# A change to a kernel

A Trainium2 kernel in raw Bass. Each change is traced through the code before it is run; then its result is given, and at the end why.

## The inputs

The reference program's inputs, by name, type and shape:

~~~text
x: float32 [4, 512, 512]
ctx_1024: float32 [4, 512, 256]
L0_xattn_in_proj_w: float32 [512, 256]
L0_xattn_conv_w: float32 [512, 1, 4]
L0_xattn_conv_b: float32 [512]
L0_xattn_x_proj_w: float32 [48, 512]
L0_xattn_dt_proj_w: float32 [512, 16]
L0_xattn_dt_proj_b: float32 [512]
L0_xattn_A_log: float32 [512, 16]
L0_xattn_D: float32 [512]
L0_ffn_gate_w: float32 [16, 512]
L0_ffn_sgate_w: float32 [1, 512]
L0_ffn_w13: float32 [16, 704, 512]
L0_ffn_w2: float32 [16, 512, 352]
L0_ffn_shared_gate_up_w: float32 [2816, 512]
L0_ffn_shared_down_w: float32 [512, 1408]
L1_xattn_in_proj_w: float32 [512, 256]
L1_xattn_conv_w: float32 [512, 4]
L1_xattn_conv_b: float32 [512]
L1_xattn_x_proj_w: float32 [48, 512]
L1_xattn_dt_proj_w: float32 [512, 16]
L1_xattn_dt_proj_b: float32 [512]
L1_xattn_A_log: float32 [512, 16]
L1_xattn_D: float32 [512]
L1_ffn_w_gate: float32 [2048, 512]
L1_ffn_w_up: float32 [2048, 512]
L1_ffn_w_down: float32 [512, 2048]
~~~

## The kernel

This version passes the check below. Parts that the changes do not touch are left out, as marked.

~~~python
import concourse.bass as bass
from concourse import mybir
from contextlib import ExitStack
F32 = mybir.dt.float32
F16 = mybir.dt.float16
BF16 = mybir.dt.bfloat16
I32 = mybir.dt.int32
U32 = mybir.dt.uint32
ALU = mybir.AluOpType
ACT = mybir.ActivationFunctionType
AX = mybir.AxisListType
ds = bass.ds
P = 128
B, L, H = 4, 512, 512
T = B * L
TT = T // P
DM = 256
DI, NS, DC, DR = 512, 16, 4, 16
KC = DI // P
HC = KC // 2
# ... lines 21 to 29 left out
NSLOT = NSTEP * P
# ... lines 31 to 38 left out
R = 4
WR = 3
IF = 2048
FC = IF // 512
FK = IF // P
STEPS = 2 * NS
# ... lines 45 to 58 left out
def shared_place(c):
    return (c + SHIFT) % CSH
class Mem:
    def __init__(self, nc, ctx, tag):
        self.nc, self.ctx, self.tag, self.sems = nc, ctx, tag, []
    def sb(self, name, shape, dt=F32):
        return self.ctx.enter_context(self.nc.sbuf_tensor(f"{self.tag}_{name}", shape, dt))
    def ps(self, name, shape, dt=F32):
        return self.ctx.enter_context(self.nc.psum_tensor(f"{self.tag}_{name}", shape, dt))
    def sem(self, name):
        self.sems.append(self.ctx.enter_context(self.nc.semaphore(f"{self.tag}_{name}")))
        return self.sems[-1]
    def clear(self):
        with self.nc.Block() as block:
            @block.sync
            def _(sp):
                for s in self.sems:
                    sp.sem_clear(s)
class Ssm:
# ... lines 78 to 84 stand in the diff
        self.w_up = m.sb("w_up", [P, DI])
        self.cw = m.sb("cw", [P, KC, DC])
        self.cb = m.sb("cb", [P, KC])
        self.db = m.sb("db", [P, KC])
        self.alog = m.sb("alog", [P, KC, NS])
        self.A = m.sb("A", [P, KC, NS])
        self.Dv = m.sb("Dv", [P, KC])
        self.ident = m.sb("ident", [P, P])
        self.U = m.sb("U", [P, dbl, KC, L])
        self.dlt = m.sb("dlt", [P, dbl, KC, L])
# ... lines 95 to 101 stand in the diff
            self.diagD = m.sb("diagD", [P, KC, P])
        if not alone:
            self.acc = self.hs[:, 0:2, :, :].rearrange("p a b t -> p (a b) t")
            self.tmp = self.hs[:, 2:4, :, :].rearrange("p a b t -> p (a b) t")
        else:
            self.acc = m.sb("acc", [P, KC, L])[:]
# ... lines 108 to 114 stand in the diff
        self.cx_in = m.sem("cx_in")
        self.a_exp = m.sem("a_exp")
        self.a_neg = m.sem("a_neg")
        self.diag_rdy = m.sem("diag_rdy")
        self.in_rdy = m.sem("in_rdy")
        self.conv_a = m.sem("conv_a")
        self.conv_v = m.sem("conv_v")
        self.u_rdy = m.sem("u_rdy")
        self.xp_rdy = m.sem("xp_rdy")
        self.dts_rdy = m.sem("dts_rdy")
        self.bc_split = m.sem("bc_split")
        self.dtz_rdy = m.sem("dtz_rdy")
        self.ar_rdy = m.sem("ar_rdy")
        self.e_rdy = m.sem("e_rdy")
        self.t_rdy = m.sem("t_rdy")
        self.q_rdy = m.sem("q_rdy")
        self.ln_rdy = m.sem("ln_rdy")
        self.d_step = m.sem("d_step")
# ... lines 133 to 138 stand in the diff
        self.prod_done = m.sem("prod_done")
        self.acc_done = m.sem("acc_done")
        self.sum_done = m.sem("sum_done")
        self.y_init = m.sem("y_init")
        self.y_out = m.sem("y_out")
# ... lines 144 to 150 stand in the diff
                         (self.cw[:], d[f"cw{l}"].rearrange("(k p) n -> p k n", p=P)),
                         (self.cb[:], d[f"cb{l}"]), (self.db[:], d[f"db{l}"]), (self.Dv[:], d[f"D{l}"]),
                         (self.alog[:], d[f"alog{l}"].rearrange("(k p) n -> p k n", p=P))]:
            sp.dma_start(dst, src).then_inc(self.loaded, 16)
    def load_ctx(self, sp, b):
        if b:
            sp.wait_ge(self.in_rdy, KC * b)
        sp.dma_start(self.cx[:], self.d["ctxT"].rearrange("(k p) n -> p k n", p=P)[:, :, b * L:(b + 1) * L])\
          .then_inc(self.cx_in, 16)
    def store_y(self, sp, y_ssm, b):
        if self.alone:
            sp.wait_ge(self.y_out, 2 * b + 2)
        else:
            sp.wait_ge(self.acc_done, (b + 1) * STEPS + R)
        sp.dma_start(y_ssm[b * L:(b + 1) * L, :].rearrange("(k p) n -> p k n", p=P),
                     self.U[:, b % self.dbl, :, :]).then_inc(self.y_dram, 16)
    def pe_start(self, pe):
        if self.alone:
            pe.sem_inc(self.sum_done, R)
        pe.wait_ge(self.loaded, 160)
    def pe_in(self, pe, b, c):
        nc, g = self.nc, b * KC + c
        pe.wait_ge(self.cx_in, 16 * (b + 1))
        if c >= 2:
            pe.wait_ge(self.conv_v, 3 * (g - 1))
        elif b:
            pe.wait_ge(self.ar_rdy, b * KC)
            if not self.alone:
                pe.wait_ge(self.scan_done, b * STEPS + self.ring)
        for k in range(2):
            mm = nc.tensor.matmul(self.pw[c % 2][:], self.w_in[:, k, c * P:(c + 1) * P], self.cx[:, k, :],
                                  start=(k == 0), stop=(k == 1))
        mm.then_inc(self.in_rdy, 1)
    def pe_x(self, pe, b, chunks=range(KC)):
        pe.wait_ge(self.u_rdy, b + 1)
        for c in chunks:
            mm = self.nc.tensor.matmul(self.pw[0][0:96 + DR, :], self.w_x[:, c, :], self.U[:, b % self.dbl, c, :],
                                       start=(c == 0), stop=(c == KC - 1))
        if c == KC - 1:
            mm.then_inc(self.xp_rdy, 1)
    def pe_dt(self, pe, b, c):
# ... lines 192 to 197 stand in the diff
                              self.low[96:96 + DR, :], start=True, stop=True).then_inc(self.dtz_rdy, 1)
    def pe_spread_b(self, pe, b, s, n):
        pe.wait_ge(self.bu_done, s + 1)
        if not self.alone:
            pe.wait_ge(self.c_evac, s + 1)
# ... lines 203 to 212 stand in the diff
        if 2 * b + half > 0:
            pe.wait_ge(self.y_out, 2 * b + half)
        for k in range(HC):
            mm = self.nc.tensor.matmul(self.pY[k][:], self.diagD[:, half * HC + k, :],
                                       self.U[:, b % self.dbl, half * HC + k, :],
                                       start=True, stop=False, skip_group_check=True)
        mm.then_inc(self.y_init, 1)
    def pe_sum(self, pe, s, j, last=False):
        pe.wait_ge(self.prod_done, s + 1 + R)
        for k in range(HC):
            mm = self.nc.tensor.matmul(self.pY[k][:], self.ident[:], self.hs[:, j, k, :],
                                       start=False, stop=last, skip_group_check=True)
        mm.then_inc(self.sum_done, 1)
    def act_start(self, act):
        nc = self.nc
        act.wait_ge(self.loaded, 160)
# ... lines 229 to 235 stand in the diff
        act.wait_ge(self.in_rdy, b * KC + c + 1)
        if b:
            act.wait_ge(self.d_step, self.d_count(b, 0))
            if not self.alone:
                act.wait_ge(self.acc_done, b * STEPS + R)
        self.nc.scalar.activation(self.acc[:, c, :], self.pw[c % 2][:], ACT.Identity,
                                  bias=self.cb[:, c:c + 1], scale=self.cw[:, c, DC - 1:DC]).then_inc(self.conv_a, 1)
    def act_u(self, act, b):
        act.wait_ge(self.conv_v, 3 * KC * (b + 1))
        if b >= self.dbl:
            act.wait_ge(self.y_dram, 16 * (b - self.dbl + 1))
        self.nc.scalar.activation(self.U[:, b % self.dbl, :, :], self.acc, ACT.Silu).then_inc(self.u_rdy, 1)
# ... lines 248 to 253 stand in the diff
        act.wait_ge(self.dtz_rdy, b * KC + c + 1)
        nc.scalar.activation(self.acc[:, c, :], self.pw[(c + 1) % 2][:], ACT.Abs, bias=self.db[:, c:c + 1])
        nc.scalar.activation(self.dlt[:, b % self.dbl, c, :], self.pw[(c + 1) % 2][:], ACT.Relu,
                             bias=self.db[:, c:c + 1]).then_inc(self.ar_rdy, 1)
    def act_e(self, act, b, h):
        act.wait_ge(self.ar_rdy, b * KC + (h + 1) * HC)
        own = self.acc[:, h * HC:(h + 1) * HC, :]
        self.nc.scalar.activation(own, own, ACT.Exp, scale=-1.0).then_inc(self.e_rdy, 1)
    def act_ln(self, act, b, h):
        act.wait_ge(self.q_rdy, 2 * b + h + 1)
        own = self.tmp[:, h * HC:(h + 1) * HC, :]
        self.nc.scalar.activation(own, own, ACT.Ln, bias=1.0).then_inc(self.ln_rdy, 1)
    def act_c(self, act, s, j):
        act.wait_ge(self.c_rdy, s + 1)
        act.wait_ge(self.prod_done, s + 1)
        self.nc.scalar.copy(self.Cs[:, j, :], self.pC[:]).then_inc(self.c_evac, 1)
    def act_exp(self, act, b, half, s, n, j):
        nc, q = self.nc, j % self.ring
        act.wait_ge(self.scan_done, s + 1)
        for k in range(HC):
            c = half * HC + k
            ex = nc.scalar.activation(self.dA[:, q, k, 1:L], self.dlt[:, b % self.dbl, c, 1:L], ACT.Exp,
                                      scale=self.A[:, c, ds(n, 1)])
        ex.then_inc(self.exp_rdy, 1)
    def act_y(self, act, b, half):
        act.wait_ge(self.sum_done, (2 * b + half + 1) * NS + R)
        for k in range(HC):
            cp = self.nc.scalar.copy(self.U[:, b % self.dbl, half * HC + k, :], self.pY[k][:])
        cp.then_inc(self.y_out, 1)
    def dve_start(self, dve):
        nc = self.nc
        dve.wait_ge(self.loaded, 160)
        for c in range(KC if self.alone else 0):
            nc.vector.tensor_scalar(self.diagD[:, c, :], self.ident[:], self.Dv[:, c:c + 1], None,
                                    ALU.mult).then_inc(self.diag_rdy, 1)
        nc.vector.memset(self.dA[:, :, :, 0:1], 0.0).then_inc(self.diag_rdy, 1)
        dve.sem_inc(self.bu_done, 1)
        dve.sem_inc(self.scan_done, self.ring)
    def dve_conv(self, dve, b, c):
        g, acc, cw = b * KC + c, self.acc, self.cw
        dve.wait_ge(self.conv_a, g + 1)
        for t in range(1, DC):
            if t > 1:
                dve.wait_ge(self.conv_v, 3 * g + t - 1)
            self.nc.vector.scalar_tensor_tensor(
                out=acc[:, c, t:L], in0=self.pw[c % 2][:, 0:L - t], scalar=cw[:, c, DC - 1 - t:DC - t],
                in1=acc[:, c, t:L], op0=ALU.mult, op1=ALU.add).then_inc(self.conv_v, 1)
    def dve_split(self, dve, b):
        V, q, part, rest, ps = self.nc.vector, 5 * b, self.bc3[:, b % self.dbl, :], self.low[64:96, :], self.pw[0]
        dve.wait_ge(self.xp_rdy, b + 1)
        V.tensor_copy(part, ps[0:96, :]).then_inc(self.bc_split, 1)
        dve.wait_ge(self.bc_split, q + 1)
        V.tensor_tensor(rest, ps[64:96, :], part[64:96, :], ALU.subtract).then_inc(self.bc_split, 1)
        V.tensor_tensor(part[32:64, :], ps[32:64, :], part[32:64, :], ALU.subtract).then_inc(self.bc_split, 1)
        dve.wait_ge(self.bc_split, q + 3)
        V.tensor_copy(part[64:96, :], rest).then_inc(self.bc_split, 1)
        dve.wait_ge(self.bc_split, q + 4)
        V.tensor_tensor(part[64:96, :], rest, part[64:96, :], ALU.subtract).then_inc(self.bc_split, 1)
    def dve_t(self, dve, b, h):
        V, e, t = self.nc.vector, self.acc[:, h * HC:(h + 1) * HC, :], self.tmp[:, h * HC:(h + 1) * HC, :]
# ... lines 314 to 317 left out
    def dve_delta(self, dve, b, h):
        V, own = self.nc.vector, slice(h * HC, (h + 1) * HC)
# ... lines 320 to 325 left out
    def dve_du(self, dve, b, h):
        V, own = self.nc.vector, slice(h * HC, (h + 1) * HC)
        dve.wait_ge(self.d_step, self.d_count(b, h) + 2)
        V.tensor_tensor(self.du[:, b % self.dbl, own, :], self.dlt[:, b % self.dbl, own, :],
                        self.U[:, b % self.dbl, own, :], ALU.mult).then_inc(self.d_step, 1)
# ... lines 331 to 333 left out
    def dve_bu(self, dve, b, half, s):
        dve.wait_ge(self.b_rdy, s + 1)
        dve.wait_ge(self.scan_done, s + self.ring)
        self.nc.vector.tensor_tensor(self.bu[:], self.du[:, b % self.dbl, half * HC:(half + 1) * HC, :],
                                     self.pB[:].unsqueeze(1).to_broadcast([P, HC, L]), ALU.mult).then_inc(self.bu_done, 1)
    def dve_scan(self, dve, s, j):
        q = j % self.ring
        dve.wait_ge(self.sum_done if self.alone else self.acc_done, s + 1)
        dve.wait_ge(self.exp_rdy, s + 1)
        dve.wait_ge(self.bu_done, s + 2)
        self.nc.vector.tensor_tensor_scan(self.hs[:, j, :, :].rearrange("p k t -> p (k t)"),
                                          self.dA[:, q, :, :].rearrange("p k t -> p (k t)"),
                                          self.bu[:].rearrange("p k t -> p (k t)"),
                                          0.0, ALU.mult, ALU.add).then_inc(self.scan_done, 1)
    def dve_step(self, dve, b, half, s, j):
        self.dve_bu(dve, b, half, s)
        self.dve_scan(dve, s, j)
    def pool_start(self, pool):
        pool.sem_inc(self.prod_done, R)
        if not self.alone:
            pool.sem_inc(self.acc_done, R)
    def pool_y_init(self, pool, b):
        U = self.U[:, b % self.dbl, :, :]
        pool.wait_ge(self.d_step, self.d_count(b + 1, 0))
        self.nc.gpsimd.tensor_tensor(U, U, self.Dv[:].unsqueeze(2).to_broadcast([P, KC, L]), ALU.mult)\
            .then_inc(self.y_init, 1)
        pool.wait_ge(self.y_init, b + 1)
    def pool_add(self, pool, b, half, s, j):
        Y = self.U[:, b % self.dbl, half * HC:(half + 1) * HC, :]
        pool.wait_ge(self.prod_done, s + 1 + R)
        pool.wait_ge(self.acc_done, s + R)
# ... lines 365 to 373 stand in the diff
        m = Mem(nc, ctx, "ssm0")
        S = Ssm(nc, m, 0, d, dbl=2, ring=R, alone=True)
        NST = B * STEPS
        NCH = NST // 2
        CW = NEX * WE // NCH
        wst = m.sb("wst", [P, 2, CW])
        whi = m.sb("whi", [P, 2, CW], F16)
        wlo = m.sb("wlo", [P, 2, CW], F16)
        x_in = m.sem("x_in")
        w_in = [m.sem(f"w_in{i}") for i in range(2)]
        hi_rdy = m.sem("hi_rdy")
        ws_rdy = m.sem("ws_rdy")
        lo_rdy = m.sem("lo_rdy")
        w_out = [m.sem(f"w_out{i}") for i in range(2)]
        AT = 25
        LAG = R - 1
        AHEAD = 2
        def cut(w, j):
            return w[:, j * CW:(j + 1) * CW]
        def place(s):
            return s // STEPS, s // NS % 2, s % NS, s % STEPS
        with nc.Block() as block:
            @block.sync
            def _(sp):
                S.load(sp)
                S.load_ctx(sp, 0)
# ... lines 400 to 405 stand in the diff
                    sp.dma_start(cut(d["w_hi"], j), whi[:, k, :]).then_inc(w_out[k], 16)
# ... lines 407 to 412 stand in the diff
                sp.wait_ge(S.y_dram, 16 * B)
            @block.tensor
            def _(pe):
                def prologue(b, at):
                    if at in (0, 1, 4, 5):
                        S.pe_in(pe, b, at if at < 4 else at - 2)
                    if at in (9, 10):
                        S.pe_x(pe, b, range(HC * (at - 9), HC * (at - 8)))
                    if at in (12, 13, 14, 15):
                        S.pe_dt(pe, b, at - 12)
                S.pe_start(pe)
                for at in range(AT):
                    prologue(0, at)
                pe.wait_ge(S.diag_rdy, KC + 1)
                for s in range(NST):
                    b, half, n, at = place(s)
# ... lines 429 to 435 stand in the diff
                        S.pe_sum(pe, s - LAG, (s - LAG) % R, last=(n == LAG - 1))
                    if b + 1 < B:
                        prologue(b + 1, at)
                for s in range(NST, NST + LAG):
                    S.pe_sum(pe, s - LAG, (s - LAG) % R, last=(s == NST + LAG - 1))
            @block.scalar
            def _(act):
                def prologue(b, at):
                    if at in (1, 2, 5, 6):
                        S.act_conv(act, b, at - 1 if at < 5 else at - 3)
                    if at == 7 and b + 1 < B:
                        S.load_ctx(act, b + 1)
                    if at == 8:
                        S.act_u(act, b)
                    if at == 11:
                        S.act_dt(act, b)
                    if at in (13, 14, 15, 16):
                        S.act_z(act, b, at - 13)
                    if at in (17, 18):
# ... lines 455 to 458 left out
                def exp(s):
                    b, half, n, _ = place(s)
                    if n == 0:
                        act.wait_ge(S.d_step, S.d_count(b, half) + 2)
                    S.act_exp(act, b, half, s, n, s % R)
                def high(j):
                    k = j % 2
                    act.wait_ge(w_in[k], 16 * (j // 2) + 16)
                    if j >= 2:
                        act.wait_ge(w_out[k], 32 * (j // 2))
                    nc.scalar.activation(whi[:, k, :], wst[:, k, :], ACT.Copy, scale=WS).then_inc(hi_rdy, 1)
                def scaled(j):
                    k = j % 2
                    act.wait_ge(hi_rdy, j + 1)
                    nc.scalar.activation(wst[:, k, :], wst[:, k, :], ACT.Copy, scale=WS).then_inc(ws_rdy, 1)
                S.act_start(act)
                for at in range(AT):
                    prologue(0, at)
                for s in range(AHEAD):
                    exp(s)
                for s in range(NST):
# ... lines 480 to 486 stand in the diff
                            S.store_y(act, y_ssm, b - 1)
                    if s % 2 == 0:
                        high(s // 2)
                    else:
                        scaled(s // 2)
                    if b + 1 < B:
                        prologue(b + 1, at)
                S.act_y(act, B - 1, 1)
                S.store_y(act, y_ssm, B - 1)
            @block.vector
            def _(dve):
                def prologue(b, at):
                    if at in (2, 3, 6, 7):
                        S.dve_conv(dve, b, at - 2 if at < 6 else at - 4)
                    if at == 11:
                        S.dve_split(dve, b)
                    if at in (18, 19):
                        S.dve_t(dve, b, at - 18)
                    if at in (21, 23):
# ... lines 506 to 511 left out
                for s in range(NST):
                    b, half, n, at = place(s)
                    if n == 0:
                        dve.wait_ge(S.d_step, S.d_count(b, half) + 3)
                    S.dve_step(dve, b, half, s, s % R)
                    if b + 1 < B:
                        prologue(b + 1, at)
            @block.gpsimd
            def _(pool):
                S.pool_start(pool)
                for s in range(NST):
                    S.pool_step(pool, s, s % R)
# ... lines 524 to 531 left out
def gate(nc, l, d, X, y_ssm, r):
    with ExitStack() as ctx:
        m = Mem(nc, ctx, f"gate{l}")
        ident = m.sb("ident", [P, P])
        Y = m.sb("Y", [P, TT, L])
# ... lines 537 to 543 left out
        G = m.sb("G", [P, TT, L])
        xn = m.sb("xn", [P, 4, H])
        wr = m.sb("wr", [P, HK, E + 1])
        pt = [m.ps(f"pt{i}", [P, KC, P]) for i in range(4)]
        pn = [m.ps(f"pn{i}", [P, HK, P]) for i in range(2)]
        plog = m.ps("plog", [P, TT, 32])
        loaded = m.sem("loaded")
        y_in = [m.sem(f"y_in{i}") for i in range(B)]
# ... lines 552 to 567 left out
        with nc.Block() as block:
            @block.sync
            def _(sp):
                sp.dma_start(ident[:], d["ident"]).then_inc(loaded, 16)
# ... lines 572 to 580 left out
            def _(dve):
# ... lines 582 to 590 left out
                nc.vector.scalar_tensor_tensor(out=nmr[:, 0, :], in0=mv[:, :, 0], scalar=-1.0, in1=rstd[:, 0, :],
                                               op0=ALU.mult, op1=ALU.mult).then_inc(ln_rdy, 1)
# ... lines 593 to 606 left out
                def layernorm(b):
# ... lines 608 to 611 left out
                    nc.vector.scalar_tensor_tensor(out=nmr[:, 1, own], in0=r["mv"][:, own, 0], scalar=-1.0,
                                                   in1=rstd[:, 1, own], op0=ALU.mult, op1=ALU.mult).then_inc(ln_rdy, 1)
                    dve.wait_ge(ln_rdy, b + 2)
                    for c in range(KC):
# ... lines 616 to 619 left out
                        nc.vector.tensor_scalar(xn[:, i % 4, :], X[:, i, :], rstd[:, 1, i:i + 1], nmr[:, 1, i:i + 1],
                                                ALU.mult, ALU.add).then_inc(xn_rdy, 1)
                add(0)
                add(1)
                for b in range(B):
                    if l == 0:
                        layernorm(b)
                    if b + 2 < B:
                        add(b + 2)
            @block.scalar
            def _(act):
                for b in range(B):
# ... lines 632 to 644 left out
                def evac(b):
                    for c in range(KC):
# ... lines 647 to 650 left out
                        nc.scalar.copy(xT[:, i % 4, :, :], pn[i % 2][:]).then_inc(xT_rdy, 1)
                if l == 0:
                    second(0)
                    second(1)
                    for b in range(B):
                        evac(b)
                        if b + 2 < B:
                            second(b + 2)
                    act.wait_ge(lg_rdy, TT)
                    nc.scalar.copy(r["logit"][:], plog[:, :, 0:E + 1]).then_inc(lg_out, 1)
            @block.gpsimd
            def _(pool):
                for i in range(TT):
                    pool.wait_ge(y_in[i // KC], 16)
                    pool.wait_ge(g_rdy, i + 1)
                    nc.gpsimd.tensor_tensor(Y[:, i, :], Y[:, i, :], G[:, i, :], ALU.mult).then_inc(yg_rdy, 1)
            @block.tensor
            def _(pe):
                pe.wait_ge(loaded, NLOAD)
                def y_transpose(b):
                    pe.wait_ge(yg_rdy, (b + 1) * KC)
                    for t in range(KC):
# ... lines 673 to 675 left out
                        for c in range(KC):
                            tr = nc.tensor.transpose(pt[i % 4][:, c, :], Y[:, b * KC + c, t * P:(t + 1) * P], ident[:])
                        tr.then_inc(tr_rdy, 1)
                def router(b):
                    for t in range(KC):
# ... lines 681 to 684 left out
                        for k in range(HK):
                            tr = nc.tensor.transpose(pn[i % 2][:, k, :], xn[:, i % 4, k * P:(k + 1) * P], ident[:])
# ... lines 687 to 696 left out
                for b in range(B):
                    if b + 2 < B:
# ... lines 699 to 702 left out
def routing(nc, d, r):
    with ExitStack() as ctx:
# ... lines 705 to 738 left out
        pr_ = m.ps("pr", [P, TT * E])
        pc = m.ps("pc", [P, TT * E])
        pi = m.ps("pi", [P, NSTEP])
# ... lines 742 to 750 left out
        with nc.Block() as block:
            @block.sync
            def _(sp):
                for dst, n in [(tri, "tri"), (ones, "ones"), (e_of, "e_of"), (thr, "thr"), (col, "col"), (tok, "tok")]:
                    sp.dma_start(dst[:], d[n]).then_inc(loaded, 16)
                sp.dma_start(turn[:], d["turn"]).then_inc(loaded, 16)
                for c in range(CSH):
                    for z, src in enumerate((d["w_hi"], d["w_lo"])):
                        to = (2 * shared_place(c) + z) * WC
                        for a, n, e, i in shared_pieces(c):
                            w = src[:, (E + e) * WE:(E + e + 1) * WE]
# ... lines 762 to 768 left out
            def _(act):
# ... lines 770 to 773 left out
            def _(dve):
# ... lines 775 to 783 left out
                V.tensor_tensor(ex[:], logit, mx[:].unsqueeze(2).to_broadcast([P, TT, E]), ALU.subtract).then_inc(mx_rdy, 1)
# ... lines 785 to 787 left out
                own(V.tensor_tensor(ex[:], ex[:], ri[:].unsqueeze(2).to_broadcast([P, TT, E]), ALU.mult))
# ... lines 789 to 795 left out
                for k in range(TOPK):
                    q = V.tensor_tensor(oh[:, k, :, :], e_of[:].unsqueeze(1).to_broadcast([P, TT, E]),
                                        idf[:, :, k:k + 1].to_broadcast([P, TT, E]), ALU.is_equal)
# ... lines 799 to 808 left out
                own(V.tensor_tensor(cmp[:], off[:, TT, :].unsqueeze(2).to_broadcast([P, E, TT]),
                                    thr[:].unsqueeze(1).to_broadcast([P, E, TT]), ALU.is_gt))
                own(V.reduce_sum(nt[:], cmp[:], AX.X))
                own(V.tensor_scalar(nt[:], nt[:], 1.0, None, ALU.max))
                own(V.tensor_tensor_scan(incl[:], one_e[:], nt[:], 0.0, ALU.mult, ALU.add))
                own(V.tensor_tensor(start[:], incl[:], nt[:], ALU.subtract))
                own(V.scalar_tensor_tensor(out=base[:], in0=start[:].unsqueeze(1).to_broadcast([P, TT, E]), scalar=float(P),
                                           in1=off[:, 0:TT, :], op0=ALU.mult, op1=ALU.add))
                own(V.tensor_tensor(base[:], base[:], pr_[:].rearrange("p (t e) -> p t e", e=E), ALU.add))
                for k in range(TOPK):
                    q = V.tensor_tensor(oh[:, k, :, :], oh[:, k, :, :], base[:], ALU.mult)
# ... lines 820 to 829 left out
                for g in range(TT * TOPK):
# ... lines 831 to 834 left out
                    V.tensor_scalar(ohs[:, g % 4, :], col[:, 0:NSTEP], stf[:, i, k:k + 1], tok[:, i:i + 1],
                                    ALU.is_equal, ALU.mult).then_inc(oh_rdy, 1)
                own(V.tensor_tensor(scm[:], start[0:1, :].unsqueeze(1).to_broadcast([1, NSTEP, E]),
                                    col[0:1, 0:NSTEP].unsqueeze(2).to_broadcast([1, NSTEP, E]), ALU.is_le))
# ... lines 839 to 841 left out
                own(V.tensor_tensor(scm[:], scm[:], turn[:].unsqueeze(1).to_broadcast([1, NSTEP, E]), ALU.mult))
# ... lines 843 to 847 left out
            def _(pe):
# ... lines 849 to 859 left out
def experts_and_ssm(nc, d, r, X, y_ssm):
    with ExitStack() as ctx:
        m = Mem(nc, ctx, "moe")
        S = Ssm(nc, m, 1, d, dbl=1, ring=2, alone=False)
        ident = S.ident
# ... lines 865 to 880 left out
        pgu = [m.ps(f"pgu{i}", [P, 512]) for i in range(2)]
        pys = [m.ps(f"pys{i}", [P, H]) for i in range(2)]
        px = m.ps("px", [P, HK, P])
        pg, pu, py = pgu[0][:, 0:IE], pgu[1][:, 0:IE], pys[0]
# ... lines 885 to 914 left out
        PRO = 5
        PER = PRO + STEPS
        NE0 = B * PER - NSTEP
# ... lines 918 to 925 left out
        def step(b, at):
            return b * STEPS + at - PRO, (at - PRO) // NS, (at - PRO) % NS
        with nc.Block() as block:
            @block.sync
            def _(sp):
# ... lines 931 to 936 left out
                for n in range(E):
# ... lines 938 to 943 left out
                    for z, src in enumerate((d["w_hi"], d["w_lo"])):
                        sp.dma_start(Wx[:, (n + 1) % WR, z, :], src[:, n * WE:(n + 1) * WE]).then_inc(w_in, 16)
                    sp.wait_ge(w_in, 32 * (n + 1))
                    sp.sem_inc(w_rdy, 1)
                sp.wait_ge(S.y_dram, 16 * B)
            @block.gpsimd
            def _(pool):
# ... lines 951 to 955 left out
                for slot in range(NU + NSTEP):
# ... lines 957 to 967 left out
                    s, half, n = step(b, at)
                    if at == PRO:
                        S.pool_y_init(pool, b)
                    else:
                        S.pool_add(pool, b, (at - PRO - 1) // NS, s - 1, (s - 1) % R)
                    S.pool_step(pool, s, s % R)
                    if at == PER - 1:
                        S.pool_add(pool, b, half, s, s % R)
            @block.tensor
            def _(pe):
                def sx_transpose(i):
# ... lines 979 to 981 left out
                    for k in range(HK):
                        tr = nc.tensor.transpose(px[:, k, :], xg[:, i % 2, k * P:(k + 1) * P], ident[:])
# ... lines 984 to 1012 left out
                def x_transpose(g):
                    pe.wait_ge(xg_in[g % 2], 16 * (g // 2) + 16)
                    pe.wait_ge(xl_rdy, g) if g else pe.wait_ge(sx_lo, TT)
                    for k in range(HK):
                        tr = nc.tensor.transpose(px[:, k, :], xg[:, g % 2, k * P:(k + 1) * P], ident[:])
                    tr.then_inc(tx_rdy, 1)
                def down(g, w):
                    pe.wait_ge(htl_rdy, g + 1)
                    pe.wait_ge(py_read, g) if g else pe.wait_ge(s_y, TT)
                    for q, (_, n) in enumerate(ICH):
# ... lines 1023 to 1026 left out
                def h_transpose(g):
                    pe.wait_ge(hh_rdy, g + 1)
                    pe.wait_ge(htl_rdy, g) if g else pe.wait_ge(s_y, TT)
                    for q, (o, n) in enumerate(ICH):
                        tr = nc.tensor.transpose(ph[0:n, q, :], hh[:, o:o + n], ident[:])
                    tr.then_inc(th_rdy, 1)
                def up(g, w, n, between):
                    pe.wait_ge(xl_rdy, g + 1)
                    pe.wait_ge(w_rdy, n)
                    for k in range(HK):
                        if k == 2:
                            between()
                        for xt, z in ((xth, 0), (xth, 1), (xtl, 0)):
                            for ps, o in ((pg, 0), (pu, IE)):
                                mm = nc.tensor.matmul(ps, xt[:, k, :], w_of(w, z, P, k * 2 * IE + o, IE),
# ... lines 1042 to 1047 left out
                for slot in range(NU + NSTEP):
                    g = slot - NU
                    b, at = entry(slot)
                    s, half, n = step(b, at) if at is not None and at >= PRO else (None, None, None)
# ... lines 1052 to 1056 left out
                    def spread_c():
                        if s is not None:
                            S.pe_spread_c(pe, b, s, n)
# ... lines 1060 to 1099 left out
            def _(act):
# ... lines 1101 to 1112 left out
                def sh_high(u):
# ... lines 1114 to 1116 left out
                    nc.scalar.copy(hsh[:, u % 3, :], pgu[u % 2][:, TS:2 * TS]).then_inc(s_hi, 1)
# ... lines 1118 to 1120 left out
                def h_hi(g):
                    act.wait_ge(th_rdy, g + 1)
                    nc.scalar.copy(hth[:, 0:2, :], ph[:, 0:2, :])
                    nc.scalar.copy(hth[0:96, 2, :], ph[0:96, 2, :]).then_inc(hth_rdy, 1)
# ... lines 1125 to 1138 left out
                for slot in range(NU + NSTEP):
                    g = slot - NU
                    b, at = entry(slot)
                    s, half, n = step(b, at) if at is not None and at >= PRO else (None, None, None)
# ... lines 1143 to 1146 left out
                    if s is not None:
                        if at == PRO:
                            act.wait_ge(S.d_step, S.d_count(b + 1, 0))
                        S.act_exp(act, b, half, s, n, s % R)
# ... lines 1151 to 1161 left out
                    if s is not None:
                        S.act_c(act, s, s % R)
# ... lines 1164 to 1170 left out
                    if at == 1:
                        S.act_conv(act, b, 2)
                        S.act_conv(act, b, 3)
                        if b + 1 < B:
# ... lines 1175 to 1190 left out
                S.store_y(act, y_ssm, B - 1)
# ... lines 1192 to 1194 left out
            def _(dve):
                def sx_low(i):
# ... lines 1197 to 1199 left out
                    nc.vector.scalar_tensor_tensor(out=xsl[:, t % 2, :, own], in0=px[:], scalar=XS, in1=xsh[:, t % 2, :, own],
                                                   op0=ALU.mult, op1=ALU.subtract).then_inc(sx_lo, 1)
                def sh_silu_up(u):
                    g_, u_, s_ = pgu[u % 2][:, 0:TS], pgu[u % 2][:, TS:2 * TS], sgs[:, u % 2, 0:TS]
                    dve.wait_ge(s_sg, u + 1)
                    nc.vector.scalar_tensor_tensor(out=s_, in0=s_, scalar=1.0, in1=g_,
                                                   op0=ALU.add, op1=ALU.mult).then_inc(s_t1, 1)
                    dve.wait_ge(s_t1, u + 1)
                    nc.vector.scalar_tensor_tensor(out=u_, in0=u_, scalar=0.5 * HS / (XS * WS) ** 2, in1=s_,
                                                   op0=ALU.mult, op1=ALU.mult).then_inc(s_hh, 1)
# ... lines 1210 to 1213 left out
                def sh_y(t):
                    dve.wait_ge(s_dn, CSH * (t + 1))
                    for q in range(2):
                        i = 2 * t + q
                        nc.vector.scalar_tensor_tensor(out=X[:, i, :], in0=pys[q][:], scalar=sigs[:, i:i + 1], in1=X[:, i, :],
                                                       op0=ALU.mult, op1=ALU.add).then_inc(s_y, 1)
                def x_lo(g):
                    dve.wait_ge(xh_rdy, g + 1)
                    nc.vector.scalar_tensor_tensor(out=xtl[:], in0=px[:], scalar=XS, in1=xth[:],
                                                   op0=ALU.mult, op1=ALU.subtract).then_inc(xl_rdy, 1)
# ... lines 1224 to 1228 left out
                def silu_up(g):
                    dve.wait_ge(sg_rdy, g + 1)
                    nc.vector.scalar_tensor_tensor(out=sg, in0=sg, scalar=1.0, in1=pg,
                                                   op0=ALU.add, op1=ALU.mult).then_inc(gt_rdy, 1)
                    dve.wait_ge(gt_rdy, g + 1)
                    nc.vector.scalar_tensor_tensor(out=hh, in0=pu, scalar=0.5 * HS / (XS * WS) ** 2, in1=sg,
                                                   op0=ALU.mult, op1=ALU.mult).then_inc(hh_rdy, 1)
                nc.vector.tensor_scalar(sigs[:], r["sig"][:], 1.0 / (HS * WS), None, ALU.mult).then_inc(sg_scl, 1)
# ... lines 1237 to 1240 left out
                for slot in range(NU + NSTEP):
                    g = slot - NU
                    b, at = entry(slot)
                    s, half, n = step(b, at) if at is not None and at >= PRO else (None, None, None)
                    if g >= 0:
                        x_lo(g)
                    if s is not None:
                        if at == PRO:
                            dve.wait_ge(S.d_step, S.d_count(b + 1, 0))
                        S.dve_bu(dve, b, half, s)
# ... lines 1251 to 1255 left out
                    if s is not None:
                        S.dve_scan(dve, s, s % R)
# ... lines 1258 to 1281 left out
def combine(nc, d, r, X, Wq, wsc):
    with ExitStack() as ctx:
# ... lines 1284 to 1287 left out
        W = m.sb("W", [P, NP, IF])
# ... lines 1289 to 1293 left out
        pa = m.ps("pa", [P, 4])
# ... lines 1295 to 1306 left out
        src = [d[n].rearrange("(k p) n -> k p n", p=P)[k] for n in ("w_gate", "w_up") for k in range(4)]
        src += [d["w_down"].rearrange("(g k p) n -> g p k n", k=4, p=P)[k] for k in range(4)]
        with nc.Block() as block:
            @block.sync
            def _(sp):
                sp.dma_start(ones[:], d["ones"]).then_inc(ones_in, 16)
                for n in range(NP):
                    dst = W[:, n, :] if n < 8 else W[:, n, :].rearrange("p (k n) -> p k n", k=4)
                    sp.dma_start(dst, src[n]).then_inc(w_in[n], 16)
            @block.gpsimd
            def _(pool):
# ... lines 1318 to 1325 left out
            def _(pe):
# ... lines 1327 to 1330 left out
            def _(act):
# ... lines 1332 to 1344 left out
            def _(dve):
# ... lines 1346 to 1355 left out
                def scales():
                    dve.wait_ge(all_rdy, 1)
                    V.tensor_scalar(wsc[:], pa[:, 0:3], 1.0 / (H * IF), EPS, ALU.mult, ALU.add).then_inc(sc_rdy, 1)
# ... lines 1359 to 1363 left out
                for g in range(TT * TOPK):
# ... lines 1365 to 1368 left out
                    V.scalar_tensor_tensor(out=X[:, i, :], in0=yr[:, g % NR, :], scalar=r["w8"][:, i, k:k + 1],
                                           in1=X[:, i, :], op0=ALU.mult, op1=ALU.add).then_inc(used, 1)
# ... lines 1371 to 1379 left out
def quant_ffn(nc, d, r, X, Wq, wsc, out):
    with ExitStack() as ctx:
        m = Mem(nc, ctx, "ffn")
        ident = m.sb("ident", [P, P], BF16)
# ... lines 1384 to 1398 left out
        pg = [m.ps(f"pg{i}", [P, 512]) for i in range(2)]
        pu = [m.ps(f"pu{i}", [P, 512]) for i in range(2)]
        pt = [m.ps(f"pt{i}", [P, 8, P], BF16) for i in range(2)]
        pd = m.ps("pd", [P, H])
# ... lines 1403 to 1426 left out
        with nc.Block() as block:
            @block.sync
            def _(sp):
                sp.dma_start(ident[:], d["ident_bf"]).then_inc(loaded, 16)
# ... lines 1431 to 1435 left out
            def _(dve):
# ... lines 1437 to 1446 left out
                V.scalar_tensor_tensor(out=nmr[:], in0=mv[:, :, 0], scalar=-1.0, in1=rstd[:], op0=ALU.mult,
                                       op1=ALU.mult).then_inc(ln_rdy, 1)
                def x_scale(i):
# ... lines 1450 to 1452 left out
                    own(V.tensor_scalar(s[:, 1:2], s[:, 0:1], 1.0 / 127.0, EPS, ALU.mult, ALU.add))
                    V.tensor_scalar(s[:, 3:4], s[:, 1:2], wsc[:, 0:1], None, ALU.mult)
                    V.tensor_scalar(s[:, 4:5], s[:, 1:2], wsc[:, 1:2], None, ALU.mult)
                    V.reciprocal(s[:, 2:3], s[:, 1:2]).then_inc(xs_rdy, 1)
                def add(i):
                    dve.wait_ge(dn_rdy, i + 1)
                    V.scalar_tensor_tensor(out=X[:, i, :], in0=pd[:], scalar=sh[:, i, 3:4], in1=X[:, i, :],
                                           op0=ALU.mult, op1=ALU.add).then_inc(x_rdy, 1)
                x_scale(0)
                x_scale(1)
                for i in range(TT):
                    dve.wait_ge(xs_rdy, i + 1)
                    for f in range(FC):
                        g, own_f = i * FC + f, gg[:, i % 2, f * 512:(f + 1) * 512]
                        dve.wait_ge(sg_rdy, g + 1)
                        V.scalar_tensor_tensor(out=own_f, in0=pu[g % 2][:], scalar=sx[:, i, 4:5], in1=own_f,
                                               op0=ALU.mult, op1=ALU.mult).then_inc(gh_rdy, 1)
# ... lines 1470 to 1475 left out
                    own(V.tensor_scalar(s[:, 1:2], s[:, 0:1], 1.0 / 127.0, EPS, ALU.mult, ALU.add))
                    V.tensor_scalar(s[:, 3:4], s[:, 1:2], wsc[:, 2:3], None, ALU.mult)
# ... lines 1478 to 1482 left out
                    for a in range(2):
                        half = slice(a * IF // 2, (a + 1) * IF // 2)
                        dve.wait_ge(rnd_rdy, 2 * i + a + 1)
                        V.tensor_scalar(hq[:, i % 2, half], gg[:, i % 2, half], -ROUND, 127.0, ALU.add,
# ... lines 1487 to 1491 left out
            def _(act):
# ... lines 1493 to 1505 left out
                def x_evac(i):
                    act.wait_ge(tx_rdy, i + 1)
                    nc.scalar.copy(xqT[:, i % 2, :, :], pt[0][:, 0:HK, :]).then_inc(xqT_rdy, 1)
                def h_evac(i, a):
                    act.wait_ge(th_rdy, 2 * i + a + 1)
                    nc.scalar.copy(hqT[:, i % 2, 8 * a:8 * a + 8, :], pt[a][:]).then_inc(hqT_rdy, 1)
# ... lines 1512 to 1516 left out
                for i in range(TT):
# ... lines 1518 to 1533 left out
                    for a in range(2):
                        half = gg[:, i % 2, a * IF // 2:(a + 1) * IF // 2]
                        nc.scalar.activation(half, half, ACT.Identity, bias=rnd[:], scale=sh[:, i, 2:3]).then_inc(rnd_rdy, 1)
# ... lines 1537 to 1539 left out
            def _(pool):
# ... lines 1541 to 1547 left out
            def _(pe):
                pe.wait_ge(loaded, 16)
                def x_transpose(i):
# ... lines 1551 to 1553 left out
                    for k in range(HK):
                        tr = nc.tensor.transpose(pt[0][:, k, :], xq[:, i % 2, k * P:(k + 1) * P], ident[:])
                    tr.then_inc(tx_rdy, 1)
                def h_transpose(i, a):
# ... lines 1558 to 1562 left out
                    for k in range(8):
                        o = (8 * a + k) * P
                        tr = nc.tensor.transpose(pt[a][:, k, :], hq[:, i % 2, o:o + P], ident[:])
# ... lines 1566 to 1576 left out
                for i in range(TT):
                    pe.wait_ge(xqT_rdy, i + 1)
                    for f in range(FC):
                        g = i * FC + f
                        if g >= 2:
                            pe.wait_ge(gh_rdy, g - 1)
                        for ps, w in ((pg, 0), (pu, 1)):
                            for k in range(HK):
                                mm = nc.tensor.matmul(ps[g % 2][:], xqT[:, i % 2, k, :], Wq[w][:, k, f * 512:(f + 1) * 512],
                                                      start=(k == 0), stop=(k == HK - 1))
                        mm.then_inc(gu_rdy, 1)
                        if i and f in (1, 2):
                            h_transpose(i - 1, f - 1)
                    if i + 1 < TT:
                        x_transpose(i + 1)
                    if i:
                        down(i - 1)
                for a in range(2):
                    h_transpose(TT - 1, a)
                down(TT - 1)
def bass_program(nc, d, out):
# ... lines 1598 to 1603 stand in the diff
        X = m.sb("X", [P, TT, H])
        ssm_first(nc, d, X, y_ssm)
        r = {
            "xn_d": nc.dram_tensor("xn_d", (T, H), F32).ap(),
            "y_d": nc.dram_tensor("y_d", (NSLOT, H), F32).ap(),
            "mv": m.sb("mv", [P, TT, 2]),
            "logit": m.sb("logit", [P, TT, E + 1]),
            "sig": m.sb("sig", [P, TT]),
            "w8": m.sb("w8", [P, TT, 8]),
            "pos": m.sb("pos", [P, TT, TOPK], U32),
            "idx": m.sb("idx", [P, NSTEP], U32),
            "tab": m.sb("tab", [1, 2, NSTEP], I32),
            "first": m.sb("first", [1, E], I32),
            "sw_in": [m.sem(f"sw_in{c}") for c in range(CSH)],
        }
        gate(nc, 0, d, X, y_ssm, r)
        with nc.sbuf_tensor("all_Wreg", [P, 2 * CSH * WC], F16) as Wreg:
            r["Wreg"] = Wreg
            routing(nc, d, r)
# ... lines 1623 to 1628 left out
def layouts(inputs):
# ... lines 1630 to 1633 left out
    d = {
        "x": c(a["x"].reshape(T, H)),
        "ctxT": c(a["ctx_1024"].reshape(T, DM).T),
        "ident": np.eye(P, dtype=np.float32),
        "sel": c((p[:96, None, None] % (2 * NS) == np.arange(2 * NS)[None, :, None])
                 * np.ones((1, 1, P))).astype(mybir.dt.np(BF16)),
    }
    d.update({
# ... lines 1642 to 1650 left out
        "tab": np.array([[g // TT + 1, g // TT % WR, g % TT] if g < NA else [0] * 3
                         for g in range(NALL)], np.int32).T.copy()[None],
# ... lines 1653 to 1658 left out
    for l in range(2):
        w = {k[len(f"L{l}_xattn_"):]: v for k, v in a.items() if k.startswith(f"L{l}_xattn_")}
# ... lines 1661 to 1682 left out
def kernel(**inputs):
# ... lines 1684 to 1688 left out
    aps = {k[3:]: nc.dram_tensor(k, v.shape, mybir.dt.from_np(v.dtype), kind="ExternalInput").ap()
           for k, v in arrays.items()}
    out = nc.dram_tensor("out_0_dram", (T, H), F32, kind="ExternalOutput").ap()
    bass_program(nc, aps, out)
    r = run_bass_kernel_spmd(nc, [arrays], core_ids=[0])
    return r.results[0]["out_0_dram"].reshape(B, L, H)
~~~

## The check

Each version is built for the chip and then run in the instruction-level simulator with its race detector on. The run must end, and the outputs must be finite and agree with the reference within bounds. A version can fail by a data race, a semaphore race, a deadlock, NaN or inf, wrong values, a read of memory that it has not written, or a refusal by the build. The simulator fills memory that was never written with NaN and refuses most reads of bytes that still belong to an earlier tile.

## Change 1, to the kernel above

~~~diff
--- before.py
+++ after.py
@@ -78,7 +78,8 @@
     def __init__(self, nc, m, l, d, dbl, ring, alone):
         self.alone = alone
         self.nc, self.l, self.d, self.dbl, self.ring = nc, l, d, dbl, ring
-        self.sel = m.sb("sel", [96, 2 * NS, P], BF16)
+        nsel = NS if alone else 2 * NS
+        self.sel = m.sb("sel", [96, nsel, P], BF16)
         self.cx = m.sb("cx", [P, 2, L])
         self.w_in = m.sb("w_in", [P, 2, DI])
         self.w_x = m.sb("w_x", [P, KC, 96 + DR])
@@ -95,7 +96,7 @@
         self.du = m.sb("du", [P, dbl, KC, L])
         self.bc3 = m.sb("bc3", [96, dbl, L], BF16)
         self.low = m.sb("low", [P, L])
-        self.Cs = m.sb("Cs", [P, R, L])
+        self.Cs = m.sb("Cs", [P, NS if alone else R, L])
         self.dA = m.sb("dA", [P, ring, HC, L])
         self.hs = m.sb("hs", [P, R, HC, L])
         if alone:
@@ -108,7 +109,7 @@
             self.tmp = m.sb("tmp", [P, KC, L])[:]
         self.bu = m.ps("bu", [P, HC, L])
         self.pB = m.ps("pB", [P, L])
-        self.pC = m.ps("pC", [P, L]) if alone else self.pB
+        self.pC = None if alone else self.pB
         self.pY = [m.ps(f"pY{k}", [P, L]) for k in range(HC)] if alone else None
         self.pw = [m.ps(f"pw{i}", [P, L]) for i in range(2)] if alone else [self.bu[:, k, :] for k in range(2)]
         self.loaded = m.sem("loaded")
@@ -133,6 +134,9 @@
         self.b_rdy = m.sem("b_rdy")
         self.c_rdy = m.sem("c_rdy")
         self.c_evac = m.sem("c_evac")
+        self.cf_rdy = m.sem("cf_rdy")
+        self.cd_in = m.sem("cd_in")
+        self.cs_in = [m.sem(f"cs_in{n}") for n in range(NS if alone else 0)]
         self.exp_rdy = m.sem("exp_rdy")
         self.bu_done = m.sem("bu_done")
         self.scan_done = m.sem("scan_done")
@@ -144,7 +148,7 @@
         self.y_dram = m.sem("y_dram")
     def load(self, sp):
         d, l = self.d, self.l
-        for dst, src in [(self.ident[:], d["ident"]), (self.sel[:], d["sel"]),
+        for dst, src in [(self.ident[:], d["ident"]), (self.sel[:], d["sel"][:, 0:NS if self.alone else 2 * NS, :]),
                          (self.w_in[:], d[f"w_in{l}"].rearrange("(k p) n -> p k n", p=P)),
                          (self.w_x[:], d[f"w_x{l}"].rearrange("(k p) n -> p k n", p=P)),
                          (self.w_up[96:96 + DR, :], d[f"w_up{l}"]),
@@ -192,6 +196,8 @@
         pe.wait_ge(self.dts_rdy, b + 1)
         if c == 1:
             pe.wait_ge(self.bc_split, 5 * (b + 1))
+            if self.alone:
+                pe.wait_ge(self.cf_rdy, b + 1)
         if c >= 2:
             pe.wait_ge(self.ar_rdy, b * KC + c - 1)
         self.nc.tensor.matmul(self.pw[(c + 1) % 2][:], self.w_up[96:96 + DR, c * P:(c + 1) * P],
@@ -203,10 +209,7 @@
         self.nc.tensor.matmul(self.pB[:], self.sel[:, ds(n, 1), :], self.bc3[:, b % self.dbl, :],
                               start=True, stop=True).then_inc(self.b_rdy, 1)
     def pe_spread_c(self, pe, b, s, n):
-        if self.alone:
-            pe.wait_ge(self.c_evac, s + 1)
-        else:
-            pe.wait_ge(self.bu_done, s + 2)
+        pe.wait_ge(self.bu_done, s + 2)
         self.nc.tensor.matmul(self.pC[:], self.sel[:, ds(n + NS, 1), :], self.bc3[:, b % self.dbl, :],
                               start=True, stop=True).then_inc(self.c_rdy, 1)
     def pe_y_init(self, pe, b, half):
@@ -229,7 +232,8 @@
         nc.scalar.activation(self.alog[:], self.alog[:], ACT.Exp).then_inc(self.a_exp, 1)
         act.wait_ge(self.a_exp, 1)
         nc.scalar.activation(self.A[:], self.alog[:], ACT.Copy, scale=-1.0).then_inc(self.a_neg, 1)
-        act.sem_inc(self.c_evac, 1)
+        if not self.alone:
+            act.sem_inc(self.c_evac, 1)
         act.wait_ge(self.a_neg, 1)
         act.wait_ge(self.diag_rdy, KC + 1 if self.alone else 1)
     def act_conv(self, act, b, c):
@@ -248,6 +252,11 @@
     def act_dt(self, act, b):
         act.wait_ge(self.xp_rdy, b + 1)
         self.nc.scalar.copy(self.low[96:96 + DR, :], self.pw[0][96:96 + DR, :]).then_inc(self.dts_rdy, 1)
+        if self.alone:
+            act.wait_ge(self.bc_split, 5 * b + 3)
+            if b:
+                act.wait_ge(self.cd_in, 16 * b)
+            self.nc.scalar.copy(self.low[0:2 * NS, :], self.pw[0][0:2 * NS, :]).then_inc(self.cf_rdy, 1)
     def act_z(self, act, b, c):
         nc = self.nc
         act.wait_ge(self.u_rdy, b + 1)
@@ -365,9 +374,14 @@
         self.nc.gpsimd.tensor_tensor(Y, Y, self.hs[:, j, :, :], ALU.add).then_inc(self.acc_done, 1)
     def pool_step(self, pool, s, j):
         pool.wait_ge(self.scan_done, s + 1 + self.ring)
-        pool.wait_ge(self.c_evac, s + 2)
+        if self.alone:
+            i = s % NS
+            pool.wait_ge(self.cs_in[i], 16 * (s // STEPS + 1))
+        else:
+            i = j
+            pool.wait_ge(self.c_evac, s + 2)
         self.nc.gpsimd.tensor_tensor(self.hs[:, j, :, :], self.hs[:, j, :, :],
-                                     self.Cs[:, j:j + 1, :].to_broadcast([P, HC, L]), ALU.mult)\
+                                     self.Cs[:, i:i + 1, :].to_broadcast([P, HC, L]), ALU.mult)\
             .then_inc(self.prod_done, 1)
 def ssm_first(nc, d, X, y_ssm):
     with ExitStack() as ctx:
@@ -400,6 +414,16 @@
                 for j in range(2):
                     sp.dma_start(wst[:, j, :], cut(d["w_all"], j)).then_inc(w_in[j], 16)
                 sp.dma_start(X[:], d["x"].rearrange("(i p) n -> p i n", p=P)).then_inc(x_in, 16)
+                def c_spread(b, n):
+                    if n == 0:
+                        sp.wait_ge(S.cf_rdy, b + 1)
+                        sp.dma_start(d["c_d"][b], S.low[NS:2 * NS, :]).then_inc(S.cd_in, 16)
+                        sp.wait_ge(S.cd_in, 16 * (b + 1))
+                    if b:
+                        sp.wait_ge(S.prod_done, R + (b - 1) * STEPS + NS + n + 1)
+                    sp.dma_start(S.Cs[:, n, :], d["c_d"][b, n:n + 1, :].to_broadcast([P, L])).then_inc(S.cs_in[n], 16)
+                for n in range(NS):
+                    c_spread(0, n)
                 for j in range(NCH):
                     k = j % 2
                     sp.wait_ge(lo_rdy, j + 1)
@@ -407,6 +431,10 @@
                     sp.dma_start(cut(d["w_lo"], j), wlo[:, k, :]).then_inc(w_out[k], 16)
                     if j + 2 < NCH:
                         sp.dma_start(wst[:, k, :], cut(d["w_all"], j + 2)).then_inc(w_in[k], 16)
+                    b, half, n, _ = place(2 * j)
+                    if half and b + 1 < B:
+                        c_spread(b + 1, n)
+                        c_spread(b + 1, n + 1)
                 sp.wait_ge(x_in, 16)
                 for k in range(2):
                     sp.wait_ge(w_out[k], 16 * NCH)
@@ -429,7 +457,6 @@
                     if at == 0:
                         pe.wait_ge(S.bc_split, 5 * (b + 1))
                     S.pe_spread_b(pe, b, s, n)
-                    S.pe_spread_c(pe, b, s, n)
                     if n == LAG:
                         S.pe_y_init(pe, b, half)
                     if s >= LAG:
@@ -480,7 +507,6 @@
                     b, half, n, at = place(s)
                     if s + AHEAD < NST:
                         exp(s + AHEAD)
-                    S.act_c(act, s, s % R)
                     if n == LAG - 1 and s >= NS:
                         S.act_y(act, b - 1 + half, 1 - half)
                         if not half:
@@ -1598,6 +1624,7 @@
     d = dict(d)
     for name in ("w_hi", "w_lo"):
         d[name] = nc.dram_tensor(name, (P, NEX * WE), F16).ap()
+    d["c_d"] = nc.dram_tensor("c_d", (B, NS, L), F32).ap()
     y_ssm = nc.dram_tensor("y_ssm", (T, L), F32).ap()
     with ExitStack() as ctx:
         m = Mem(nc, ctx, "all")
~~~

### Trace

1. The hunks in order.
 - `sel` has 16 column blocks when alone, 32 otherwise.
 - `Cs` has 16 rows when alone, R=4 otherwise.
 - `pC` is dropped when alone.
 - New semaphores: `cf_rdy`, `cd_in`, `cs_in[0..15]`.
 - The `sel` load is sliced.
 - `pe_dt` at c=1 waits on `cf_rdy`.
 - `pe_spread_c` keeps only its `bu_done` wait.
 - `act_start` skips the `c_evac` increment when alone.
 - `act_dt` copies `pw[0][0:32]` to `low[0:32]`.
 - `pool_step` waits on `cs_in[i]` and reads `Cs[:, s % NS]`.
 - SP gains `c_spread`, before and inside the weight loop.
 - PE loses `pe_spread_c`, ACT loses `act_c`.
 - DRAM tensor `c_d` (B, NS, L) is added.

2. Are the right bytes sent? `sel` is `p % 32 == n`, and `bc3` rows 0:96 hold three split parts of the same 32 values. B is therefore index 0..15 and C is 16..31 of each group. `pw[0][0:32]` holds the full fp32 values before splitting, so `S.low[NS:2 * NS, :]` is C in fp32. Row n of `c_d[b]` goes to all partitions of `Cs[:, n, :]`, the value the old selector matmul rebuilt. The remaining use of `sel` is `ds(n, 1)` with n at most 15, inside 16 blocks. The load count stays at ten DMAs, 160. Values agree.

3. Does the new ACT read of `pw[0]` meet DVE or PE there? `dve_split` reads PSUM in its first three instructions, raising `bc_split` to 5b+3; the last two touch only SBUF. `act.wait_ge(self.bc_split, 5 * b + 3)` puts the new read after all three. The older copy reads partitions 96:112, another quadrant than DVE's 0:96. PE writes `pw[1]` for c=0 and `pw[0]` for c=1, the latter behind `cf_rdy` b+1. Later writers of `pw[0]`, c=3 and the next `pe_in`, follow c=1 on PE and wait on `ar_rdy`. Closed.

4. `low[0:32]`: who else uses it? `rest` is `low[64:96]` and the dt rows are 96:112, so the ranges are disjoint. For b=1 ACT waits `cd_in` 16, the finished store of batch 0; for b=3 it waits 48. SP's store waits `cf_rdy` b+1. The write and read of `c_d[b]` are separated by `sp.wait_ge(S.cd_in, 16 * (b + 1))`. The Trainium skill's DMA page says that only the full completion count orders a DMA that reads another's output; that count is what is waited for.

5. `Cs` reuse. For b=0 the rows are fresh, and step 0 waits `cs_in[0]` 16. Row n is read at steps n and 16+n. `c_spread(1, 0)` waits R+0+16+0+1 = R+17, reached when step 16's product is done: the last reader of row 0. `c_spread(1, 15)` waits R+32, step 31. `c_spread(3, 15)` waits R+64+32, step 95. Pool step 32 waits `cs_in[0]` 32; step 127 waits `cs_in[15]` 64. Each `cs_in[n]` has one DMA in flight, since its next issue follows a product that waited for the previous count. No mixed increments.

6. Is every row loaded? SP calls happen for `half` = 1 and b below 3: j=8..15 gives n=0,2,..,14, each with n+1. All 16 rows come for batch 1; j=24..31 and 40..47 do batches 2 and 3. In the last batch none is issued. Complete.

7. Can SP stall the others for ever? At the start SP issues the loads, both `wst` loads and X, then waits `cf_rdy` 1. ACT's prologue reaches it at at=11, needing `bc_split` 3 from DVE's at=11 and no `cd_in`. At j=15 SP waits step 31's product. ACT's exp for step 31 is issued in iteration 29. PE's sum for step 27, needed by scan 31, is in iteration 30. ACT's `high(15)` at s=30 needs the load issued in SP iteration 13, and `high(16)` at s=32 needs the load and stores issued in iteration 14, all before the stall. At j=8 SP waits `cf_rdy` 2, set by ACT at s=11, which needs `cd_in` 16 from before the loop. At s=43 ACT needs `cd_in` 32, issued at j=8. The producer of `lo_rdy` stands in left-out lines; SP's wait on it is unchanged and comes before the new ones. No cycle in the printed lines.

8. What waits leave with `act_c` and `pe_spread_c`? ACT's `prod_done` s+1 guarded only the old `Cs` ring. PE's `c_evac` guarded `pC`. `dA` is still guarded by `scan_done` s+1, and `hs` by `sum_done` before the scan. `pB` is still guarded by `bu_done`. `bc3[b % 2]` is rewritten after `xp_rdy` b+1, whose matmul follows the batch b-2 spreads on PE, and the skill's TensorE page has matmuls completing in program order. `U` keeps its `y_dram` wait, `pY` its `y_out` wait. ACT and PE run no further ahead than those allow.

9. The other layer, alone false: 32 `sel` blocks, R rows of `Cs`, `c_evac` increment kept, `bu_done` wait kept. `cs_in` is empty there. Identical behaviour.

10. Legality: ACT reads PSUM at partition 0, fp32, and writes SBUF. The spread DMA repeats only its source, which the skill allows, and its destination names 128 partitions once. Both DMAs are fp32 to fp32, with no cast on SP.

11. Space. Growth is 24576 − 4096 = 20480 bytes per partition. Known tensors: parameters, `sel`, `cx` and `ident` 17264; U, dlt, du 49152; bc3 and low 4096; Cs 32768; dA and hs 32768; diagD 2048; acc and tmp 16384; X 32768. The sum is 187248. Against about 212,800 that leaves about 25,600 for wst, whi and wlo, which take 16·CW, so CW may reach about 1,600. NEX and WE are in left-out lines, so the total cannot be completed. `plog` with 32 columns keeps E at 31 or less. The ICH shapes 128, 128, 96 suggest IE=352 and WE=4352, so CW=68·NEX and up to 23 experts fit. Space remains the open point. PSUM falls to seven banks when alone.

12. The riskiest new access is the refill of `Cs[:, n, :]` while the pool still multiplies. It closes with `sp.wait_ge(S.prod_done, R + (b - 1) * STEPS + NS + n + 1)`. No race, cycle or wrong value follows from the printed lines. The residual risk is a refusal for SBUF space, so the forecast is a pass.

Verdict before the run: it passes the check (chance of passing: 84 in 100).

### Result

The version passed the check. It also gave the right result on a Trainium2 chip.

## Why change 1 passed

A near version failed with a data race:

~~~text
PsumBankConflict: PSUM bank conflict (core 0): Activation READ(ssm0_pw0) and the earlier DVE READ(ssm0_pw0) both use PSUM bank 5, partitions 0-31, and nothing orders them: the earlier instruction is DVE instruction #18 and engine Activation is only synchronized with DVE instructions through #17.
Prior Instruction I-2210 : DVE TensorCopy wait:S[ssm0_xp_rdy]>=1 out=[dt.bfloat16@ssm0_bc3_set:[[1024, 96], [1, 512]]] in=[dt.float32@ssm0_pw0_set:[[512, 96], [1, 512]]]  update:S[ssm0_bc_split]++1
Current Instruction I-1276 : ACT TensorCopy out=[dt.float32@ssm0_low_set:[[512, 32], [1, 512]]] in=[dt.float32@ssm0_pw0_set:[[512, 32], [1, 512]]]  update:S[ssm0_cf_rdy]++1
~~~

From that version to this one:

~~~diff
--- before.py
+++ after.py
@@ -254,4 +254,5 @@
         self.nc.scalar.copy(self.low[96:96 + DR, :], self.pw[0][96:96 + DR, :]).then_inc(self.dts_rdy, 1)
         if self.alone:
+            act.wait_ge(self.bc_split, 5 * b + 3)
             if b:
                 act.wait_ge(self.cd_in, 16 * b)
~~~

The new ACT copy `self.nc.scalar.copy(self.low[0:2 * NS, :], self.pw[0][0:2 * NS, :])` reads a PSUM bank that DVE's `dve_split` reads at the same stage. Both start from `xp_rdy` b+1, which orders each after PE but not against each other. `act.wait_ge(self.bc_split, 5 * b + 3)` orders them: the first three split instructions are the ones that read `pw[0]`, and each adds 1. The last two touch only SBUF.

The near version lacks just that line. Its message names the pair: the DVE TensorCopy of `ps[0:96, :]` (I-2210) and the ACT TensorCopy (I-1276), both reading bank 5, partitions 0-31. ACT had followed DVE only through #17, and the copy is #18. The rule comes from the message and from the Trainium skill's PSUM page: two engines may not access one bank and 32-partition quadrant at once, and reads against reads count. That page measured a hardware error and mostly wrong data for colliding readers; the near version on a chip is not run.

The older ACT copy of `pw[0][96:96 + DR, :]` needs no such wait, since DVE stays in partitions 0:96.

The other risk, refilling `Cs[:, n, :]`, is held by the `prod_done` wait: R+17 for row 0 of batch 1, after step 16, its last reader.

The trace in hindsight. Step 3 decided it: it counted three PSUM reads in `dve_split` and matched them to `5 * b + 3`, the very line the near version lacks. Step 12 ranked the `Cs` refill as riskier; that access is closed too.

One false detail in step 7: the `lo_rdy` wait "comes before the new ones". `c_spread(0, n)` runs before the loop, so its waits on `cf_rdy` 1 and `cd_in` 16 precede the first `lo_rdy` wait. The step had itself placed the `cf_rdy` wait at the start, and the conclusion stands.

Step 7 rested on the unseen `lo_rdy` producer, and step 11 on unseen NEX and WE with a guessed IE. The pass settles both doubts: the build found space and the run ended. The recounted 187248 bytes and the margin of about 25,600 agree.

To carry over. When a change adds a second engine's read of a PSUM tile, check that a semaphore orders it before or after every read by the other engine in the same bank and 32-partition quadrant; a shared wait on the producing matmul does not order two readers.
